# Node stage: per-bank handshakes between the key/value relation matmuls and their two PSUM evacuators

A Trainium2 kernel in raw Bass, reviewed for correctness before it was run.

## The reference

~~~python
import numpy as np
import jax
import jax.numpy as jnp
def _softmax(x, axis=-1):
    return jax.nn.softmax(x, axis=axis)
def _gelu(x):
    return jax.nn.gelu(x, approximate=True)
def _silu(x):
    return jax.nn.silu(x)
def _sigmoid(x):
    return jax.nn.sigmoid(x)
def _layernorm(x, axis=-1, eps=1e-05):
    m = jnp.mean(x, axis=axis, keepdims=True)
    v = jnp.var(x, axis=axis, keepdims=True)
    return (x - m) / jnp.sqrt(v + eps)
def _scatter_add(tgt, idx, src, axis=0):
    return tgt.at[idx].add(src)
def _segment_sum(src, seg, n):
    return jax.ops.segment_sum(src, seg, n)
kernel_name = 'mk_gnn_preln_d1_gnn_r8_7d2c9c'
def setup_inputs(seed: int=0):
    np.random.seed(seed)
    _w = jnp.asarray
    def _rec_inputs():
        import jax
        import jax.numpy as jnp
        _gk = jax.random.key(seed)
        x = -0.000202 + 1 * jax.random.normal(jax.random.fold_in(_gk, 1), (6250, 128), jnp.float32)
        src = jax.random.randint(jax.random.fold_in(_gk, 2), (100000,), 0, 6250, jnp.int32)
        dst = jnp.minimum((6250 * jax.random.uniform(jax.random.fold_in(_gk, 3), (100000,)) ** 2.0).astype(jnp.int32), 49999)
        _o = jnp.argsort(dst, stable=True)
        src = src[_o]
        dst = dst[_o]
        edge_type_8 = jax.random.randint(jax.random.fold_in(_gk, 12), (100000,), 0, 8, jnp.int32)
        node_type_8 = jax.random.randint(jax.random.fold_in(_gk, 13), (6250,), 0, 8, jnp.int32)
        return (x, src, dst, edge_type_8, node_type_8)
    x, src, dst, edge_type_8, node_type_8 = _rec_inputs()
    def _L0_gnn_setup():
        import jax, jax.numpy as jnp
        import numpy as np
        N = 6250
        E = 50000
        HID = 128
        H = 8
        HS = HID // H
        TN = 8
        R = 8
        L = 2
        OUT = 128
        EPS = 1e-05
        SQRT_D = float(np.sqrt(HS))
        def typed_linear(x, types, W):
            out = jnp.zeros((x.shape[0], W.shape[-1]), x.dtype)
            for t in range(W.shape[0]):
                out = out + jnp.where((types == t)[:, None], x @ W[t], 0.0)
            return out
        def rel_apply(h, etype, W):
            out = jnp.zeros_like(h)
            for r in range(W.shape[1]):
                out = out + jnp.where((etype == r)[:, None, None], jnp.einsum('ehi,hio->eho', h, W[:, r]), 0.0)
            return out
        def gt_layer(x, src, dst, ntype, etype, Wk, Wq, Wv, Wa, pri, Watt, Wmsg, skip, g, b):
            n = x.shape[0]
            k = typed_linear(x, ntype, Wk).reshape(n, H, HS)
            q = typed_linear(x, ntype, Wq).reshape(n, H, HS)
            v = typed_linear(x, ntype, Wv).reshape(n, H, HS)
            k_j, q_i, v_j = (k[src], q[dst], v[src])
            kw = rel_apply(k_j, etype, Watt)
            a = (kw * q_i).sum(-1) * pri[:, etype].T / SQRT_D
            amax = jax.ops.segment_max(a, dst, num_segments=n)
            ex = jnp.exp(a - amax[dst])
            den = jax.ops.segment_sum(ex, dst, num_segments=n)
            alpha = ex / (den[dst] + 1e-16)
            m = rel_apply(v_j, etype, Wmsg)
            agg = jax.ops.segment_sum(alpha[..., None] * m, dst, num_segments=n)
            out = jax.nn.silu(typed_linear(agg.reshape(n, HID), ntype, Wa))
            al = jax.nn.sigmoid(skip[ntype])[:, None]
            out = out * al + x * (1.0 - al)
            mu = out.mean(-1, keepdims=True)
            var = ((out - mu) ** 2).mean(-1, keepdims=True)
            return (out - mu) / jnp.sqrt(var + EPS) * g + b
        key = jax.random.key(seed)
        ks = jax.random.split(key, 12)
        s = 1.0 / np.sqrt(HID)
        sh = 1.0 / np.sqrt(HS)
        return {'x': jax.random.normal(ks[0], (N, HID), jnp.float32), 'edge_index': jax.random.randint(ks[1], (2, E), 0, N, dtype=jnp.int32), 'ntype': jax.random.randint(ks[2], (N,), 0, TN, dtype=jnp.int32), 'etype': jax.random.randint(ks[3], (E,), 0, R, dtype=jnp.int32), 'Wk': jax.random.normal(ks[4], (L, TN, HID, HID), jnp.float32) * s, 'Wq': jax.random.normal(ks[5], (L, TN, HID, HID), jnp.float32) * s, 'Wv': jax.random.normal(ks[6], (L, TN, HID, HID), jnp.float32) * s, 'Wa': jax.random.normal(ks[7], (L, TN, HID, HID), jnp.float32) * s, 'pri': jnp.ones((L, H, R), jnp.float32), 'Watt': jax.random.normal(ks[8], (L, H, R, HS, HS), jnp.float32) * sh, 'Wmsg': jax.random.normal(ks[9], (L, H, R, HS, HS), jnp.float32) * sh, 'skip': jnp.ones((L, TN), jnp.float32), 'ln_g': jnp.ones((L, HID), jnp.float32), 'ln_b': jnp.zeros((L, HID), jnp.float32), 'Wff': jax.random.normal(ks[10], (HID, OUT), jnp.float32) * s, 'bff': jnp.zeros((OUT,), jnp.float32)}
    _L0_gnn_all = _L0_gnn_setup()
    _L0_gnn_in = {k: v for k, v in _L0_gnn_all.items() if k in ('Wk', 'Wq', 'Wv', 'Wa', 'pri', 'Watt', 'Wmsg', 'skip', 'ln_g', 'ln_b', 'Wff', 'bff')}
    del _L0_gnn_all
    return {'x': x, 'src': src, 'dst': dst, 'edge_type_8': edge_type_8, 'node_type_8': node_type_8, 'L0_gnn_Wk': _L0_gnn_in['Wk'], 'L0_gnn_Wq': _L0_gnn_in['Wq'], 'L0_gnn_Wv': _L0_gnn_in['Wv'], 'L0_gnn_Wa': _L0_gnn_in['Wa'], 'L0_gnn_pri': _L0_gnn_in['pri'], 'L0_gnn_Watt': _L0_gnn_in['Watt'], 'L0_gnn_Wmsg': _L0_gnn_in['Wmsg'], 'L0_gnn_skip': _L0_gnn_in['skip'], 'L0_gnn_ln_g': _L0_gnn_in['ln_g'], 'L0_gnn_ln_b': _L0_gnn_in['ln_b'], 'L0_gnn_Wff': _L0_gnn_in['Wff'], 'L0_gnn_bff': _L0_gnn_in['bff']}
def reference(x, src, dst, edge_type_8, node_type_8, L0_gnn_Wk, L0_gnn_Wq, L0_gnn_Wv, L0_gnn_Wa, L0_gnn_pri, L0_gnn_Watt, L0_gnn_Wmsg, L0_gnn_skip, L0_gnn_ln_g, L0_gnn_ln_b, L0_gnn_Wff, L0_gnn_bff):
    import jax
    import jax.numpy as jnp
    def _L0_gnn_ref(x, edge_index, ntype, etype, Wk, Wq, Wv, Wa, pri, Watt, Wmsg, skip, ln_g, ln_b, Wff, bff):
        import jax, jax.numpy as jnp
        import numpy as np
        N = 6250
        E = 50000
        HID = 128
        H = 8
        HS = HID // H
        TN = 8
        R = 8
        L = 2
        OUT = 128
        EPS = 1e-05
        SQRT_D = float(np.sqrt(HS))
        def typed_linear(x, types, W):
            out = jnp.zeros((x.shape[0], W.shape[-1]), x.dtype)
            for t in range(W.shape[0]):
                out = out + jnp.where((types == t)[:, None], x @ W[t], 0.0)
            return out
        def rel_apply(h, etype, W):
            out = jnp.zeros_like(h)
            for r in range(W.shape[1]):
                out = out + jnp.where((etype == r)[:, None, None], jnp.einsum('ehi,hio->eho', h, W[:, r]), 0.0)
            return out
        def gt_layer(x, src, dst, ntype, etype, Wk, Wq, Wv, Wa, pri, Watt, Wmsg, skip, g, b):
            n = x.shape[0]
            k = typed_linear(x, ntype, Wk).reshape(n, H, HS)
            q = typed_linear(x, ntype, Wq).reshape(n, H, HS)
            v = typed_linear(x, ntype, Wv).reshape(n, H, HS)
            k_j, q_i, v_j = (k[src], q[dst], v[src])
            kw = rel_apply(k_j, etype, Watt)
            a = (kw * q_i).sum(-1) * pri[:, etype].T / SQRT_D
            amax = jax.ops.segment_max(a, dst, num_segments=n)
            ex = jnp.exp(a - amax[dst])
            den = jax.ops.segment_sum(ex, dst, num_segments=n)
            alpha = ex / (den[dst] + 1e-16)
            m = rel_apply(v_j, etype, Wmsg)
            agg = jax.ops.segment_sum(alpha[..., None] * m, dst, num_segments=n)
            out = jax.nn.silu(typed_linear(agg.reshape(n, HID), ntype, Wa))
            al = jax.nn.sigmoid(skip[ntype])[:, None]
            out = out * al + x * (1.0 - al)
            mu = out.mean(-1, keepdims=True)
            var = ((out - mu) ** 2).mean(-1, keepdims=True)
            return (out - mu) / jnp.sqrt(var + EPS) * g + b
        src, dst = (edge_index[0], edge_index[1])
        emb = x
        for l in range(L):
            emb = gt_layer(emb, src, dst, ntype, etype, Wk[l], Wq[l], Wv[l], Wa[l], pri[l], Watt[l], Wmsg[l], skip[l], ln_g[l], ln_b[l])
        return emb @ Wff + bff
    edge_index = jnp.stack([src, dst])
    h = jnp.maximum(_layernorm(x, axis=-1), 0.0)
    x = x + _L0_gnn_ref(h, edge_index, node_type_8, edge_type_8, L0_gnn_Wk, L0_gnn_Wq, L0_gnn_Wv, L0_gnn_Wa, L0_gnn_pri, L0_gnn_Watt, L0_gnn_Wmsg, L0_gnn_skip, L0_gnn_ln_g, L0_gnn_ln_b, L0_gnn_Wff, L0_gnn_bff)
    return x
_drawn_inputs = setup_inputs
def setup_inputs(seed=0):
    import zlib
    import numpy as np
    out = dict(_drawn_inputs(seed))
    spreads = {'L0_gnn_pri': (1.0, 0.2),
     'L0_gnn_skip': (1.0, 0.2),
     'L0_gnn_ln_g': (1.0, 0.2),
     'L0_gnn_ln_b': (0.0, 0.1),
     'L0_gnn_bff': (0.0, 0.1)}
    factors = {}
    for name, (base, spread) in spreads.items():
        noise = np.random.default_rng([zlib.crc32(name.encode()), seed]).standard_normal(out[name].shape)
        drawn = base * np.exp(spread * noise) if base else spread * noise
        out[name] = jnp.asarray(drawn.astype(out[name].dtype))
    for name, factor in factors.items():
        out[name] = (out[name] * factor).astype(out[name].dtype)
    return out
~~~

## The kernel before

This version passed the check below.

Parts that the change does not touch are left out, as marked.

~~~python
import concourse.bass as bass
from concourse import mybir
from contextlib import ExitStack
F32 = mybir.dt.float32
BF16 = mybir.dt.bfloat16
I32 = mybir.dt.int32
ALU = mybir.AluOpType
ACT = mybir.ActivationFunctionType
AX = mybir.AxisListType
P = 128
N = 6250
E = 100000
D = 128
H = 8
HS = D // H
TN = 8
R = 8
L = 2
NT = 50
NP = NT * P
TT = N // P + TN
AWAY = 1e6
G = 14
GH = G * H
B = 56
U = 3
T = B * G
EP = T * P
Q = 112
K7 = T // Q
W = K7 * P
NB = 16
BIG = 1e30
EPS = 1e-5
NOWHERE = 200
# ... lines 36 to 44 left out
def constants(nc, sb, sem, weights):
# ... lines 46 to 63 left out
    with nc.sbuf_tensor("iota_i", [P, P], I32) as iota_i, nc.Block() as block:
# ... lines 65 to 101 left out
def edge_lists(nc, c, sem, x, ntype, dst, src, etype, edge_dst, edge_key, unsorted, tab, scratch, weights):
    full = E // W
    rest = E - full * W
    EVEN = 96
    s = Signals(sem, "lists")
    with ExitStack() as st:
        sb = lambda n, sh, d=F32: st.enter_context(nc.sbuf_tensor(n, sh, d))
        pb = lambda n, sh: st.enter_context(nc.psum_tensor(n, sh, F32))
        dsts, srcs, rels, prev = (sb(f"l_{n}", [Q, W], I32) for n in ("dst", "src", "rel", "prev"))
        lead = sb("l_lead", [1, 1], I32)
        falls, count, one = sb("l_falls", [Q, W]), sb("l_count", [Q, 1]), sb("l_one", [Q, 1])
        type_row, type_f, kind_of = sb("l_type_row", [NT, P], I32), sb("l_type_f", [NT, P]), sb("l_kind_of", [P, NT])
        one_of = sb("l_one_of", [P, TN, NT])
# ... lines 115 to 126 left out
        with nc.Block() as block:
# ... lines 128 to 149 left out
            def _(dve):
                v = nc.vector
                k = [0]
                def then(ins):
                    k[0] += 1
                    ins.then_inc(s["order"], 1)
                    dve.wait_ge(s["order"], k[0])
                def per_kind(a):
# ... lines 158 to 217 left out
                then(v.tensor_tensor(falls[:, :], prev[:, :], dsts[:, :], ALU.is_gt))
                v.reduce_sum(count[:, :], falls[:, :], axis=AX.X).then_inc(s["counted"], 1)
                then(v.tensor_copy(tile_n[:, :], c["row"][:, 0:TT]))
                then(v.tensor_tensor(reached[:, :, :], tile_n[:, :].rearrange("p (t o) -> p t o", o=1).to_broadcast([P, TT, TN]),
# ... lines 222 to 234 left out
            def _(pe):
# ... lines 236 to 243 left out
                for i in range(NT):
                    ins = t.matmul(ps_id[:, 0:2 * TT], tab["at_place"][:, i, :], numbers[:, i, :, :].rearrange("p a t -> p (a t)"),
                                   start=i == 0, stop=i == NT - 1)
                ins.then_inc(s["pe"], 1)
                pe.wait_ge(s["filled"], 7)
                pe.wait_ge(s["counted"], 1)
                t.matmul(ps[:, :], count[:, :], one[:, :], start=True, stop=True).then_inc(s["summed"], 1)
            @block.scalar
            def _(act):
# ... lines 253 to 270 left out
def edge_sort(nc, c, sem, edge_dst, edge_key, unsorted, slots):
    s = Signals(sem, "sort")
    C1, C2 = 10, 6
    with ExitStack() as st:
        sb = lambda n, sh, d=F32: st.enter_context(nc.sbuf_tensor(f"s_{n}", sh, d))
        dst, key = sb("dst", [P, T], I32), sb("key", [P, T], I32)
        dstf, number = sb("dstf", [P, T]), sb("number", [P, T])
        after, diag, same = sb("after", [P, P]), sb("diag", [P, P]), sb("same", [P, P])
        zero, count, run = sb("zero", [P, NT]), sb("count", [P, NT]), sb("run", [P, NT])
        col, rank, total, held, place = (sb(n, [P, 1]) for n in ("col", "rank", "total", "held", "place"))
        idx, key_c, to, to1 = (sb(n, [P, 1], I32) for n in ("idx", "key_c", "to", "to1"))
        ps = st.enter_context(nc.psum_tensor("s_ps", [P, P], F32))
        ps1 = st.enter_context(nc.psum_tensor("s_ps1", [P, 1], F32))
# ... lines 284 to 289 left out
        with nc.Block() as block:
            @block.sync
            def _(sp):
                with where_unsorted(sp):
# ... lines 294 to 297 left out
                    sp.wait_ge(s["put"], 16 * T)
                    sp.dma_start(count[:, :], by_node).then_inc(s["loaded"], 16)
                    sp.wait_ge(s["dv"], 4 + T * C1 + 3)
                    sp.dma_start(by_node, run[:, :]).then_inc(s["slots"], 16)
                    sp.wait_ge(s["slots"], 32)
            @block.vector
            def _(dve):
                v = nc.vector
                def chain(at):
                    k = [0]
                    def then(ins, wait=True):
                        k[0] += 1
                        ins.then_inc(s["dv"], 1)
                        if wait:
                            dve.wait_ge(s["dv"], at + k[0])
                    return then
                with where_unsorted(dve):
# ... lines 315 to 336 left out
                    dve.wait_ge(s["loaded"], 48)
                    then(v.tensor_tensor_scan(run[:, :], count[:, :], count[:, :], 0.0, ALU.add, ALU.max))
                    dve.wait_ge(s["pe"], T + 1)
                    then(v.tensor_scalar(run[:, :], run[:, :], ps1[:, 0:1], None, ALU.add))
                    then(v.tensor_tensor(run[:, :], run[:, :], count[:, :], ALU.subtract))
                    with dve.Fori(0, T) as t:
                        dve.wait_ge(s["go"], (t + T) * 3 + 2)
# ... lines 344 to 394 left out
def edge_tables(nc, c, sem, x, edge_dst, edge_key, tab, scratch):
    s = Signals(sem, "tables")
    with ExitStack() as st:
        sb = lambda n, sh, d=F32: st.enter_context(nc.sbuf_tensor(n, sh, d))
# ... lines 399 to 416 left out
        ps_t = [st.enter_context(nc.psum_tensor(f"e_ps_t{u}", [P, K7 + 1, P], F32)) for u in range(2)]
        ps_h = st.enter_context(nc.psum_tensor("e_ps_h", [P, NT], F32))
        ps_s = st.enter_context(nc.psum_tensor("e_ps_s", [P, 256], F32))
        ps_slot = st.enter_context(nc.psum_tensor("e_ps_slot", [P, 512], F32))
        LOADS = 2
        TL = TT // LOADS
        x_in = [s[f"x_in{n}"] for n in range(LOADS)]
        HALF = B // 2
        tiles_of = lambda a: a.rearrange("p (q k) -> p k q", k=K7)
        with nc.Block() as block:
            @block.sync
            def _(sp):
# ... lines 429 to 451 left out
                for n in range(LOADS):
                    part = slice(n * TL, (n + 1) * TL)
                    sp.wait_ge(x_in[n], 16 * TL)
                    sp.dma_start(scratch["rows"][n * TL * P:(n + 1) * TL * P, :].rearrange("(t p) d -> p t d", p=P), tab["x"][:, part, :]).then_inc(s["stored"], 16)
# ... lines 456 to 458 left out
            def _(dve):
                v = nc.vector
                n = [0]
                def did(ins):
                    ins.then_inc(s["dv"], 1)
                    n[0] += 1
                def then(ins):
                    did(ins)
                    dve.wait_ge(s["dv"], n[0])
                dve.wait_ge(s["loaded"], 48)
# ... lines 469 to 543 left out
            def _(pe):
# ... lines 545 to 553 left out
                t.matmul(ps_h[:, :], zero_b[:, :], zero_b[:, 0:NT], start=True, stop=False)
                def count(b, u):
                    pe.wait_ge(s["hot"], b * 2 + 2)
                    for g in range(G):
                        last = t.matmul(ps_h[:, :], hot_lo[u][:, :, g], hot_hi[u][:, :, g], start=False, stop=False)
                    last.then_inc(s["counted"], 1)
                with pe.Fori(0, HALF) as i:
                    count(i * 2, 0)
                    count(i * 2 + 1, 1)
                t.matmul(ps_h[:, :], zero_b[:, :], zero_b[:, 0:NT], start=False, stop=True).then_inc(s["counted"], 1)
                pe.wait_ge(s["dv"], 16)
# ... lines 565 to 583 left out
FLAG_STEPS = (10, 20, 30, 40)
def node_stage(nc, c, s, own, spent, l, tab, scratch, acc, weights, out):
    first, last = l == 0, l == L
    KV, NQ, AG = 3, 3, 8
    ABOUT = 4
    GROUPS = -(-NT // ABOUT)
    HALF_R = R * 2 * HS
    kv_put, q_put, ag_in = own["kv_put"], own["q_put"], own["ag_in"]
    def count(signals, at, times):
        turns = len(signals)
        before = l if signals is not ag_in else l - 1
        return 16 * (before * len(range(at % turns, TT, turns)) + times)
    with ExitStack() as st:
        sb = lambda n, sh, d=F32: st.enter_context(nc.sbuf_tensor(f"n{l}_{n}", sh, d))
        pb = lambda n, sh: st.enter_context(nc.psum_tensor(f"n{l}_{n}", sh, F32))
# ... lines 599 to 604 left out
        if first:
            off = sb("off", [P, TT])
        xr = tab["x"] if first else sb("xr", [P, TT, D]) if last else None
        if not first:
            al, by_type, gates = sb("al", [P, TT]), sb("by_type", [P, TT, TN]), sb("gates", [P, TN])
# ... lines 610 to 616 left out
        if not last:
# ... lines 618 to 621 left out
            q_sb = [sb(f"q_sb{u}", [P, D]) for u in range(NQ)]
            kv = [sb(f"kv{u}", [P, R, 2, D]) for u in range(KV)]
        else:
            wff, bff = sb("wff", [P, D]), sb("bff", [P, D])
            gain_in, shift_in = sb("gain_in", [P, D]), sb("shift_in", [P, D])
# ... lines 627 to 634 left out
        with nc.Block(no_gpsimd_drain=True) as block:
            @block.sync
            def _(sp):
# ... lines 638 to 640 left out
                if not first:
                    a_d = scratch["agg"].rearrange("(p t) d -> p t d", t=NT)
                    for k in range(GROUPS):
                        n = min(ABOUT, NT - k * ABOUT)
                        sp.wait_ge(s["agg_a" if k % 2 else "agg_v"], k // 2 + 1)
                        load(a_d[:, k * ABOUT:k * ABOUT + n, :], agg[:, k * ABOUT:k * ABOUT + n, :], s["agg_out"])
                if last:
# ... lines 648 to 653 left out
            def _(dve):
# ... lines 655 to 678 left out
                def kind(i, ahead):
                    four = regs[i // 4 % 3]
                    if ahead and i % 4 == 0:
                        dve.reg_load(four, tab["tile_type"][0:1, i:i + 4])
                    return dve.snap(four[i % 4], min_val=0, max_val=TN - 1)
# ... lines 684 to 688 left out
                        dve.wait_ge(s["qkv"], i - 2)
                    v.tensor_copy(w_of[i % 3][:, :, :], w_all[:, bass.ds(k, 1), :, :].rearrange("p o a d -> p (o a) d")).then_inc(s["w_of"], 1)
                def linear_of(i):
                    k = kind(i, True)
                    if i == 0:
                        dve.wait_ge(c["w_in"], 16 * (3 + 4 * min(l, L - 1) + l // L))
                    if i >= 3:
                        dve.wait_ge(s["lin"], i - 2)
                    v.tensor_copy(wa[i % 3][:, :], wa_all[:, bass.ds(k, 1), :].rearrange("p o d -> p (o d)")).then_inc(s["wa_of"], 1)
                def residual(i):
                    v.tensor_tensor(h[:, i, :], h[:, i, :], gain_in[:, :], ALU.mult).then_inc(s["h_gain"], 1)
                    dve.wait_ge(s["h_gain"], i + 1)
                    v.tensor_tensor(h[:, i, :], h[:, i, :], shift_in[:, :], ALU.add).then_inc(s["h_shift"], 1)
                def gate(i):
                    u = i % 2
                    dve.wait_ge(s["silu"], i + 1)
                    if last:
                        dve.wait_ge(s["h_shift"], i + 1)
                    v.tensor_tensor(act_out[u][:, :], act_out[u][:, :], h[:, i, :], ALU.subtract).then_inc(s["differ"], 1)
                def mix(i):
                    u = i % 2
                    dve.wait_ge(s["differ"], i + 1)
                    v.scalar_tensor_tensor(out=h[:, i, :], in0=act_out[u][:, :], scalar=al[:, i:i + 1], in1=h[:, i, :],
                                           op0=ALU.mult, op1=ALU.add).then_inc(s["mix"], 1)
                def statistics(i):
                    u = i % 2
                    if not first:
                        dve.wait_ge(s["mix"], i + 1)
                    if i >= 2:
                        dve.wait_ge(s["mean_var"], i - 1)
                    v.bn_stats(stats[u][:, :], xr[:, i, 0:D] if first else h[:, i, :]).then_inc(s["stats"], 1)
                def moments(i):
                    dve.wait_ge(s["stats"], i + 1)
                    v.bn_aggr(mean_var[:, i, :], stats[i % 2][:, :]).then_inc(s["mean_var"], 1)
                def variances(k):
                    four = slice(4 * k, 4 * k + 4)
                    dve.wait_ge(s["mean_var"], 4 * k + 4)
                    v.tensor_scalar(var[:, four], mean_var[:, four, 1], EPS, None, ALU.add).then_inc(s["var"], 1)
                def inverses(k):
                    four = slice(4 * k, 4 * k + 4)
                    dve.wait_ge(s["root"], k + 1)
                    v.reciprocal(rstd[:, four], var[:, four]).then_inc(s["rstd"], 1)
                    if first:
                        dve.wait_ge(s["rstd"], k + 1)
                        v.scalar_tensor_tensor(out=off[:, four], in0=mean_var[:, four, 0], scalar=-1.0, in1=rstd[:, four],
                                               op0=ALU.mult, op1=ALU.mult).then_inc(s["off"], 1)
                def normalise(i):
                    dve.wait_ge(s["rstd"], i // 4 + 1)
                    v.tensor_scalar(h[:, i, :], h[:, i, :], mean_var[:, i, 0:1], rstd[:, i:i + 1],
                                    ALU.subtract, ALU.mult).then_inc(s["norm"], 1)
                def flags(k):
                    part = slice(k * B // 4, (k + 1) * B // 4)
                    of, ranks = tab["seam"][:, part, :], tab["ranks"][:, part, :]
                    v.memset(of[:, :, 0:P + 1:P], 0.0).then_inc(s["flag_ends"], 1)
                    v.tensor_tensor(of[:, :, 1:P], ranks[:, :, 1:P], ranks[:, :, 0:P - 1], ALU.subtract).then_inc(s["flag_steps"], 1)
                    dve.wait_ge(s["flag_steps"], k + 1)
                    v.tensor_scalar(of[:, :, 1:P], of[:, :, 1:P], -BIG, None, ALU.mult).then_inc(s["flag_ends"], 1)
                def rows_out(i, q):
                    if q == 2:
                        dve.wait_ge(s["rel"], i + 1)
                        if i >= KV:
                            dve.wait_ge(kv_put[i % KV], count(kv_put, i, i // KV))
                    v.tensor_copy(kv[i % KV][:, :, :, q * 32:(q + 1) * 32].rearrange("p r a f -> p a r f"),
                                  wide[:, q, :].rearrange("p (a r f) -> p a r f", a=2, r=R)).then_inc(s["kv_v"], 1)
                def result(i):
                    if i == 0:
                        dve.wait_ge(s["xr"], 16)
                    dve.wait_ge(s["y_ps"], i + 1)
                    if i >= NQ:
                        dve.wait_ge(q_put[i % NQ], count(q_put, i, i // NQ))
                    dve.wait_ge(s["biased"], i + 1)
                    v.tensor_tensor(y[i % NQ][:, :], ps_out[:, 0:D], xr[:, i, 0:D], ALU.add).then_inc(s["y"], 1)
                def biased(i):
                    if i == 0:
                        dve.wait_ge(s["xr"], 16)
                    v.tensor_tensor(xr[:, i, 0:D], xr[:, i, 0:D], bff[:, :], ALU.add).then_inc(s["biased"], 1)
                def step(i):
                    if last and real(i):
                        result(i)
                    if real(i + 10) and not first:
                        linear_of(i + 10)
                    if real(i + 2) and not last:
                        weights_of(i + 2)
                    if last and real(i + 9):
                        residual(i + 9)
                    if real(i + 8) and not first:
                        gate(i + 8)
                    if last and real(i + 1):
                        biased(i + 1)
                    if real(i) and not last:
                        rows_out(i, 2)
                        rows_out(i, 3)
                    if first and i in FLAG_STEPS:
                        flags(FLAG_STEPS.index(i))
                    if real(i + 8) and not first:
                        mix(i + 8)
                    if real(i + 3) and (i + 3) % 4 == 0:
                        inverses((i + 3) // 4)
                    if real(i + 3) and not first:
                        normalise(i + 3)
                    if real(i + 8):
                        statistics(i + 8)
                    if real(i + 8):
                        moments(i + 8)
                        if (i + 8) % 4 == 3:
                            variances((i + 8) // 4)
                over(step)
            @block.scalar
            def _(act):
                a = nc.scalar
                if not first:
                    for k in range(1, GROUPS, 2):
                        n = min(ABOUT, NT - k * ABOUT)
                        act.wait_ge(s["sums_t"], k + 1)
                        a.activation(agg[:, k * ABOUT:k * ABOUT + n, :].rearrange("p g d -> p (g d)"), wide[:, k % 4, 0:n * D], ACT.Copy).then_inc(s["agg_a"], 1)
                    a.activation(gates[:, :], skip[:, :], ACT.Sigmoid).then_inc(s["gates"], 1)
                def sums_turned(i):
                    act.wait_ge(s["ag_ps"], i + 1)
                    if i >= 2:
                        act.wait_ge(s["lin"], i - 1)
                    a.activation(ag_t[i % 2][:, :], ps_ag[:, 0:P], ACT.Copy).then_inc(s["ag_t"], 1)
                def silu(i):
                    act.wait_ge(s["lin"], i + 1)
                    if i >= 2:
                        act.wait_ge(s["mix"], i - 1)
                    a.activation(act_out[i % 2][:, :], ps_lin[:, 0:D], ACT.Silu).then_inc(s["silu"], 1)
                def root(k):
                    four = slice(4 * k, 4 * k + 4)
                    act.wait_ge(s["var"], k + 1)
                    a.activation(var[:, four], var[:, four], ACT.Sqrt).then_inc(s["root"], 1)
                def normed(i):
                    act.wait_ge(s["off"], i // 4 + 1)
                    a.activation(h[:, i, :], xr[:, i, 0:D], ACT.Relu, bias=off[:, i:i + 1], scale=rstd[:, i:i + 1]).then_inc(s["norm"], 1)
                def rows_turned(i):
                    act.wait_ge(s["turn"], i + 1)
                    if i >= 2:
                        act.wait_ge(s["y_ps" if last else "qkv"], i - 1)
                    if first:
                        ins = a.activation(ht[i % 2][:, :], ps_turn[:, 0:P], ACT.Copy)
                    else:
                        ins = a.activation(ht[i % 2][:, :], ps_turn[:, 0:P], ACT.Identity, bias=shift[:, 0:1], scale=gain[:, 0:1])
                    ins.then_inc(s["ht"], 1)
                def rows_out(i, q):
                    if q == 0:
                        act.wait_ge(s["rel"], i + 1)
                        if i >= KV:
                            act.wait_ge(kv_put[i % KV], count(kv_put, i, i // KV))
                    a.activation(kv[i % KV][:, :, :, q * 32:(q + 1) * 32].rearrange("p r a f -> p a r f"),
                                 wide[:, q, :].rearrange("p (a r f) -> p a r f", a=2, r=R), ACT.Copy).then_inc(s["kv_a"], 1)
                def projected(i):
                    act.wait_ge(s["qkv"], i + 1)
                    if i >= 2:
                        act.wait_ge(s["rel"], i - 1)
                    a.activation(kv_t[i % 2][:, :, :], pairs(ps_out), ACT.Copy).then_inc(s["kv_t"], 1)
                def queries_out(i):
                    if i >= NQ:
                        act.wait_ge(q_put[i % NQ], count(q_put, i, i // NQ))
                    act.wait_ge(s["qkv"], i + 1)
                    a.activation(q_sb[i % NQ][:, :], ps_out[:, 2 * P:3 * P], ACT.Copy).then_inc(s["q_sb"], 1)
                def step(i):
                    if real(i) and not last:
                        rows_out(i, 0)
                        rows_out(i, 1)
                    if real(i + 1) and not last:
                        projected(i + 1)
                        queries_out(i + 1)
                    if real(i + 2):
                        rows_turned(i + 2)
                    if real(i + 4) and (i + 4) % 4 == 0:
                        root((i + 4) // 4)
                    if real(i + 3) and first:
                        normed(i + 3)
                    if real(i + 9) and not first:
                        silu(i + 9)
                    if real(i + 10) and not first:
                        sums_turned(i + 10)
                over(step)
            @block.tensor
            def _(pe):
                t = nc.tensor
                if not first:
                    for k in range(GROUPS):
                        if k >= 4:
                            pe.wait_ge(s["agg_a" if k % 2 else "agg_v"], k // 2 - 1)
                        for g in range(min(ABOUT, NT - k * ABOUT)):
                            at = (k * ABOUT + g) * P
                            ins = t.transpose(wide[:, k % 4, g * P:(g + 1) * P], acc[:, at:at + P], c["ident"][:, :])
                        ins.then_inc(s["sums_t"], 1)
                def turn_sums(i):
                    pe.wait_ge(ag_in[i % AG], count(ag_in, i, i // AG + 1))
                    if i >= 1:
                        pe.wait_ge(s["ag_t"], i)
                    t.transpose(ps_ag[:, 0:P], ag[i % AG][:, :], c["ident"][:, :]).then_inc(s["ag_ps"], 1)
                def linear(i):
                    pe.wait_ge(s["ag_t"], i + 1)
                    pe.wait_ge(s["wa_of"], i + 1)
                    if i >= 1:
                        pe.wait_ge(s["silu"], i)
                    t.matmul(ps_lin[:, 0:D], ag_t[i % 2][:, :], wa[i % 3][:, :], start=True, stop=True).then_inc(s["lin"], 1)
                def turn_rows(i):
                    pe.wait_ge(s["norm"], i + 1)
                    if i >= 1:
                        pe.wait_ge(s["ht"], i)
                    t.transpose(ps_turn[:, 0:P], h[:, i, :], c["ident"][:, :]).then_inc(s["turn"], 1)
                def project(i):
                    pe.wait_ge(s["ht"], i + 1)
                    pe.wait_ge(s["w_of"], i + 1)
                    if i >= 1:
                        pe.wait_ge(s["kv_t"], i)
                        pe.wait_ge(s["q_sb"], i)
                    w = w_of[i % 3]
                    t.matmul(ps_out[:, 0:P], w[:, 0, :], ht[i % 2][:, :], start=True, stop=True)
                    t.matmul(ps_out[:, P:2 * P], w[:, 1, :], ht[i % 2][:, :], start=True, stop=True)
                    t.matmul(ps_out[:, 2 * P:3 * P], ht[i % 2][:, :], w[:, 2, :], start=True, stop=True).then_inc(s["qkv"], 1)
                def relate(i):
                    pe.wait_ge(s["kv_t"], i + 1)
                    if i == 0:
                        pe.wait_ge(s["built"], 1)
                        if not first:
                            pe.wait_ge(s["agg_v"], -(-GROUPS // 2))
                            pe.wait_ge(s["agg_a"], GROUPS // 2)
                    else:
                        pe.wait_ge(s["kv_a"], 2 * i)
                        pe.wait_ge(s["kv_v"], 2 * i)
                    for k in range(2):
                        for q in range(4):
                            at = slice(q * 32, (q + 1) * 32)
                            ins = t.matmul(wide[:, q, k * HALF_R:(k + 1) * HALF_R], kv_t[i % 2][at, k, :],
                                           bd[k][at, :, :].rearrange("p r f -> p (r f)"), start=True, stop=True)
                    ins.then_inc(s["rel"], 1)
                def finish(i):
                    pe.wait_ge(s["ht"], i + 1)
                    if i >= 1:
                        pe.wait_ge(s["y"], i)
                    t.matmul(ps_out[:, 0:D], ht[i % 2][:, :], wff[:, :], start=True, stop=True).then_inc(s["y_ps"], 1)
                def step(i):
                    if real(i) and not last:
                        relate(i)
                    if real(i + 1) and not last:
                        project(i + 1)
                    if real(i + 9) and not first:
                        linear(i + 9)
                    if real(i + 2):
                        turn_rows(i + 2)
                    if real(i + 10) and not first:
                        turn_sums(i + 10)
                    if real(i + 1) and last:
                        finish(i + 1)
                over(step)
            @block.gpsimd
            def _(pool):
                g = nc.gpsimd
                at = lambda ap, i: bass.IndirectOffsetOnAxis(ap=ap[:, i:i + 1], axis=0)
                def gather(i):
                    if i == 0:
                        pool.wait_ge(s["blank"], AG)
                        pool.wait_ge(s["agg_out"], 16 * GROUPS)
                    if i >= AG:
                        pool.wait_ge(s["ag_ps"], i - AG + 1)
                    g.indirect_dma_start(out=ag[i % AG][:, :], out_offset=None, in_=scratch["agg"][:, :], in_offset=at(tab["sum_row"], i),
                                         bounds_check=NP - 1, oob_is_err=False).then_inc(ag_in[i % AG], 16)
                def put_q(i):
                    pool.wait_ge(s["q_sb"], i + 1)
                    g.indirect_dma_start(out=scratch["q"][:, :], out_offset=at(tab["slot"], i), in_=q_sb[i % NQ][:, :], in_offset=None,
                                         bounds_check=NP - 1, oob_is_err=False).then_inc(q_put[i % NQ], 16)
                def put_kv(i):
                    pool.wait_ge(s["kv_a"], 2 * i + 2)
                    pool.wait_ge(s["kv_v"], 2 * i + 2)
                    g.indirect_dma_start(out=scratch["kv"].rearrange("(n r) d -> n (r d)", r=R), out_offset=at(tab["id"], i),
                                         in_=kv[i % KV][:, :, :, :].rearrange("p r a d -> p (r a d)"), in_offset=None,
                                         bounds_check=N - 1, oob_is_err=False).then_inc(kv_put[i % KV], 16)
                def put_out(i):
                    pool.wait_ge(s["y"], i + 1)
                    g.indirect_dma_start(out=out[:, :], out_offset=at(tab["id"], i), in_=y[i % NQ][:, :], in_offset=None,
                                         bounds_check=N - 1, oob_is_err=False).then_inc(q_put[i % NQ], 16)
                if not first:
                    for i in range(AG - 1):
                        gather(i)
                def step(i):
                    if real(i + 9 + AG) and not first:
                        gather(i + 9 + AG)
                    if real(i):
                        if last:
                            put_out(i)
                        else:
                            put_kv(i)
                    if real(i + 1) and not last:
                        put_q(i + 1)
                over(step)
                for u in range(NQ):
                    pool.wait_ge(q_put[u], count(q_put, u, len(range(u, TT, NQ))))
                if not last:
                    for u in range(KV):
                        pool.wait_ge(kv_put[u], count(kv_put, u, len(range(u, TT, KV))))
FOUR = 4
EDGE_TILES = -(-E // P)
SIZES = (G,) * (B - 1) + (EDGE_TILES - (B - 1) * G,)
BATCHES = len(SIZES)
FIRST = tuple(sum(SIZES[:b]) for b in range(BATCHES + 1))
FOURS = tuple(tuple(range(g, min(g + FOUR, n)) for g in range(0, n, FOUR)) for n in SIZES)
GROUP = tuple(sum(len(fours) for fours in FOURS[:b]) for b in range(BATCHES + 1))
UNTIL = tuple(FIRST[b] + four[-1] + 1 for b in range(BATCHES) for four in FOURS[b])
def edge_stage(nc, c, s, rows_in, spent, l, tab, scratch, acc, weights):
    q_in = [s[f"q_in{u}"] for u in range(2)]
    ranks_in = [s[f"ranks_in{u}"] for u in range(2)]
    EARLY = 8
    with ExitStack() as st:
        sb = lambda n, sh, d=F32: st.enter_context(nc.sbuf_tensor(f"g{l}_{n}", sh, d))
        pb = lambda n, sh: st.enter_context(nc.psum_tensor(f"g{l}_{n}", sh, F32))
# ... lines 998 to 1025 left out
        def in_flight(b):
            return tuple(b - n if 0 <= b - n < BATCHES else None for n in range(3))
        def loaded(b, late):
            return 16 * sum(max(n - EARLY, 0) if late else min(n, EARLY) for n in SIZES[b % U:b + 1:U])
        def windows(engine, regs, b, g):
            if g == 0:
# ... lines 1032 to 1034 left out
        with nc.Block(no_gpsimd_drain=True) as block:
# ... lines 1036 to 1056 left out
            def _(pool):
                g_ = nc.gpsimd
                def batch(b):
                    for g in range(SIZES[b]):
                        if g % FOUR == 0 and b >= U:
                            pool.wait_ge(s["sums"], GROUP[b - U] + g // FOUR + 1)
                        at = FIRST[b] + g
# ... lines 1064 to 1067 left out
            def _(dve):
# ... lines 1069 to 1163 left out
                def step(b):
                    new, mid, old = in_flight(b)
                    has = lambda batch, k: batch is not None and k < len(FOURS[batch])
                    if has(new, 0):
                        products(new, 0)
# ... lines 1169 to 1202 left out
            def _(act):
                a = nc.scalar
                regs = [act.alloc_register(f"act_window{l}_{k}") for k in range(G)]
                def means(b, k):
                    q = GROUP[b] + k
                    for n, g in enumerate(FOURS[b][k]):
# ... lines 1209 to 1211 left out
                        if tile == 0:
                            act.wait_ge(s["zeroed"], 4)
                        else:
                            act.wait_ge(s["copied"], tile)
                        a.activation(acc[:, bass.ds(w + 1, P - 1)], ps_sum[q % 2][:, n, 1:P], ACT.Copy).then_inc(s["copied"], 1)
# ... lines 1217 to 1231 left out
                def step(b):
                    new, mid, old = in_flight(b)
                    has = lambda batch, k: batch is not None and k < len(FOURS[batch])
                    if mid is not None:
                        act.wait_ge(s["shifted"], mid + 1)
# ... lines 1237 to 1264 left out
            def _(pe):
                t = nc.tensor
                def sums(b, k):
# ... lines 1268 to 1273 left out
                    for n, g in enumerate(FOURS[b][k]):
                        ins = t.matmul(ps_sum[q % 2][:, n, :], rows[b % U][:, g, D:2 * D], hot[b % U][:, g, :], start=True, stop=True)
                    ins.then_inc(s["sums"], 1)
                def turn(b, k):
                    q = GROUP[b] + k
                    if q >= 2:
                        pe.wait_ge(s["turned"], q - 1)
                    for n, g in enumerate(FOURS[b][k]):
                        ins = t.transpose(ps_hot[q % 2][:, n, :], hot_t[b % 2][:, g, :], c["ident"][:, :])
                    ins.then_inc(s["turned_ps"], 1)
                def spread(b, k):
                    q = GROUP[b] + k
# ... lines 1286 to 1290 left out
                    for n, g in enumerate(FOURS[b][k]):
                        ins = t.matmul(ps_q[q % 2][:, n, :], hot_t[b % 2][:, g, :], qw[b % 2][:, g, :], start=True, stop=True)
                    ins.then_inc(s["spread"], 1)
                def step(b):
                    new, mid, old = in_flight(b)
                    has = lambda batch, k: batch is not None and k < len(FOURS[batch])
                    for k in range(2):
                        if has(new, k):
# ... lines 1299 to 1332 left out
CHAIN = 16
def gnn(nc: bass.Bass, x, src, dst, edge_type_8, node_type_8, Wk, Wq, Wv, Wa, pri, Watt, Wmsg, skip, ln_g, ln_b,
# ... lines 1335 to 1337 left out
    dram = lambda n, sh, d=F32: nc.dram_tensor(n, sh, d, kind="Internal").ap()
# ... lines 1339 to 1342 left out
    with ExitStack() as st:
        sb = lambda n, s, d=F32: st.enter_context(nc.sbuf_tensor(n, s, d))
        sem = lambda n: st.enter_context(nc.semaphore(n))
# ... lines 1346 to 1354 left out
        tab["x"] = early.enter_context(nc.sbuf_tensor("node_x", [P, TT, D], F32))
        tab["ranks"] = early.enter_context(nc.sbuf_tensor("tile_ranks", [GH, B, P], BF16))
        places = ExitStack()
        tab["row_b"] = places.enter_context(nc.sbuf_tensor("row_b", [P, P], BF16))
        tab["at_place"] = places.enter_context(nc.sbuf_tensor("at_place", [P, NT, P], BF16))
        tab["in_tile"] = places.enter_context(nc.sbuf_tensor("in_tile", [P, NT, TT], BF16))
# ... lines 1361 to 1363 left out
        places.close()
        own = lambda name, count: [sem(f"{name}{k}") for k in range(count)]
        put = dict(kv_put=own("nodes_kv_put", 3), q_put=own("nodes_q_put", 3), ag_in=own("nodes_ag_in", 8))
        nodes, edges = Signals(sem, "nodes"), Signals(sem, "edges")
        acc = None
# ... lines 1369 to 1375 left out
_INS = ["x", "src", "dst", "edge_type_8", "node_type_8"] + ["L0_gnn_" + n for n in (
    "Wk", "Wq", "Wv", "Wa", "pri", "Watt", "Wmsg", "skip", "ln_g", "ln_b", "Wff", "bff")]
def kernel(**inputs):
# ... lines 1379 to 1383 left out
    for name in _INS:
        a = _np.ascontiguousarray(inputs[name])
        arrays[f"in_{name}"] = a
        args.append(nc.dram_tensor(f"in_{name}", a.shape, mybir.dt.from_np(a.dtype), kind="ExternalInput").ap())
    out = nc.dram_tensor("out_nodes", (N, D), F32, kind="ExternalOutput").ap()
# ... lines 1389 to 1392 left out
~~~

## The change

The relation matmuls of a node tile fill four PSUM banks of `wide`; ScalarE empties banks 0 and 1, VectorE banks 2 and 3. Until now one signal covered all four banks, and the next tile waited for all of them to be empty. The change signals each bank when its two matmuls are done, through `rel_a` and `rel_v`, and lets each bank be refilled once its own copy has finished. The banks are visited in the order 2, 0, 1, 3, so evacuation starts early on both engines and the last `rel_v` increment still marks the end of the tile.

~~~diff
--- before.py
+++ after.py
@@ -743,12 +743,11 @@
                     v.tensor_tensor(of[:, :, 1:P], ranks[:, :, 1:P], ranks[:, :, 0:P - 1], ALU.subtract).then_inc(s["flag_steps"], 1)
                     dve.wait_ge(s["flag_steps"], k + 1)
                     v.tensor_scalar(of[:, :, 1:P], of[:, :, 1:P], -BIG, None, ALU.mult).then_inc(s["flag_ends"], 1)
                 def rows_out(i, q):
-                    if q == 2:
-                        dve.wait_ge(s["rel"], i + 1)
-                        if i >= KV:
-                            dve.wait_ge(kv_put[i % KV], count(kv_put, i, i // KV))
+                    dve.wait_ge(s["rel_v"], 2 * i + q - 1)
+                    if q == 2 and i >= KV:
+                        dve.wait_ge(kv_put[i % KV], count(kv_put, i, i // KV))
                     v.tensor_copy(kv[i % KV][:, :, :, q * 32:(q + 1) * 32].rearrange("p r a f -> p a r f"),
                                   wide[:, q, :].rearrange("p (a r f) -> p a r f", a=2, r=R)).then_inc(s["kv_v"], 1)
                 def result(i):
                     if i == 0:
@@ -828,18 +827,17 @@
                     else:
                         ins = a.activation(ht[i % 2][:, :], ps_turn[:, 0:P], ACT.Identity, bias=shift[:, 0:1], scale=gain[:, 0:1])
                     ins.then_inc(s["ht"], 1)
                 def rows_out(i, q):
-                    if q == 0:
-                        act.wait_ge(s["rel"], i + 1)
-                        if i >= KV:
-                            act.wait_ge(kv_put[i % KV], count(kv_put, i, i // KV))
+                    act.wait_ge(s["rel_a"], 2 * i + q + 1)
+                    if q == 0 and i >= KV:
+                        act.wait_ge(kv_put[i % KV], count(kv_put, i, i // KV))
                     a.activation(kv[i % KV][:, :, :, q * 32:(q + 1) * 32].rearrange("p r a f -> p a r f"),
                                  wide[:, q, :].rearrange("p (a r f) -> p a r f", a=2, r=R), ACT.Copy).then_inc(s["kv_a"], 1)
                 def projected(i):
                     act.wait_ge(s["qkv"], i + 1)
                     if i >= 2:
-                        act.wait_ge(s["rel"], i - 1)
+                        act.wait_ge(s["rel_v"], 2 * (i - 1))
                     a.activation(kv_t[i % 2][:, :, :], pairs(ps_out), ACT.Copy).then_inc(s["kv_t"], 1)
                 def queries_out(i):
                     if i >= NQ:
                         act.wait_ge(q_put[i % NQ], count(q_put, i, i // NQ))
@@ -906,17 +904,16 @@
                         pe.wait_ge(s["built"], 1)
                         if not first:
                             pe.wait_ge(s["agg_v"], -(-GROUPS // 2))
                             pe.wait_ge(s["agg_a"], GROUPS // 2)
-                    else:
-                        pe.wait_ge(s["kv_a"], 2 * i)
-                        pe.wait_ge(s["kv_v"], 2 * i)
-                    for k in range(2):
-                        for q in range(4):
-                            at = slice(q * 32, (q + 1) * 32)
+                    for q in (2, 0, 1, 3):
+                        if i >= 1:
+                            pe.wait_ge(s["kv_a" if q < 2 else "kv_v"], 2 * (i - 1) + q % 2 + 1)
+                        at = slice(q * 32, (q + 1) * 32)
+                        for k in range(2):
                             ins = t.matmul(wide[:, q, k * HALF_R:(k + 1) * HALF_R], kv_t[i % 2][at, k, :],
                                            bd[k][at, :, :].rearrange("p r f -> p (r f)"), start=True, stop=True)
-                    ins.then_inc(s["rel"], 1)
+                        ins.then_inc(s["rel_a" if q < 2 else "rel_v"], 1)
                 def finish(i):
                     pe.wait_ge(s["ht"], i + 1)
                     if i >= 1:
                         pe.wait_ge(s["y"], i)
~~~

## The check

The check is the build for the chip, then a run in the instruction-level simulator with its race detector on. The run must end, and the outputs must be finite and agree with the reference within bounds. The ways it can end:

A. it passes
B. a data race: two accesses to the same memory (SBUF, PSUM or DRAM) that nothing orders, a PSUM bank conflict among them
C. a semaphore race: a wait that different increments can meet, or an increment or clear that is not ordered with a wait and can change what the wait sees
D. deadlock or hang: instructions wait on each other for ever, whether the build finds the cycle, the simulator stops, or the run times out
E. NaN or inf turns up in an output or on the way
F. wrong values: finite, but they differ from the reference by more than the check allows
G. a read of memory that was never written or still holds another tile's data, or an access out of bounds
H. the build refuses the kernel: no space, an operand or instruction that the hardware rules do not allow, or a check of the builder such as low-precision accumulation
I. the chip stops the program with an error

## The review, before the run

`relate`, `rows_out` and `projected` run only for l = 0 and l = 1, with TT = 48 + 8 = 56 tiles each.

**Matmul to evacuation.**
- `ins.then_inc(...)` now sits inside `for q`, after both `k` matmuls, so each bank gives one increment.
- With order (2, 0, 1, 3), tile i raises `rel_a` to 2i+1 after bank 0 and 2i+2 after bank 1. ScalarE waits for `2 * i + q + 1`, the same values.
- `rel_v` reaches 2i+1 after bank 2 and 2i+2 after bank 3. VectorE waits for `2 * i + q - 1`, which for q = 2, 3 gives the same values.
- Only PE increments either semaphore, in program order, up to 112. No other increment can meet these waits.

**Evacuation to refill.**
- PE waits for `2 * (i - 1) + q % 2 + 1` on `kv_a` or `kv_v`.
- For i = 1 this is 1 for banks 0 and 2, and 2 for banks 1 and 3. These are the copies of tile 0 from that bank, because each engine runs its lower q first.
- At i = 0 the branch with `built`, `agg_v` and `agg_a` remains, so the turned sums have left `wide` before the first write.

**PSUM banks.** `HALF_R` is 256, so one q is 512 fp32, a whole 2 KiB bank. PE may now write one bank while ScalarE or VectorE reads another. The Trainium skill's PSUM page allows this on different banks. The aggregate transposes already overlap their evacuation that way through `wide[:, k % 4, ...]`. Each bank still gets k = 0 then k = 1, both with `start=True` on disjoint columns, so the written-bits evolve as before. Each row tile q keeps its own bank, so row tiles do not meet in one.

**`kv_t` reuse, the place that deserves the least trust.** `projected(i)` overwrites `kv_t[i % 2]`, which all eight matmuls of `relate(i - 2)` read. It waits for `rel_v` at 2(i−1) = 2(i−2)+2, the increment after bank 3. Bank 3 is last in the order and matmuls complete in issue order, so banks 2, 0 and 1 are covered. The old code also relied on the last matmul to stand for the earlier ones. Had bank 1 been last, this wait would leave a race.

**`kv` buffers.** The `kv_put` wait still precedes each engine's first write (q == 0, q == 2), and the second write follows on the same engine. `put_kv` still requires 2i+2 on both `kv_a` and `kv_v`.

**Ordering lost in passing.**
- After bank 1, ScalarE no longer knows that `kv_v` has reached 2i. Its other writes have their own waits: `ht` on `qkv`, `ag_t` on `lin`, `act_out` on `mix`, `var` on `var`, `h` on `off`, `q_sb` on `q_put`.
- VectorE after bank 3 knows that `kv_a` reached 2i, because PE waited for it at bank 1. Only the bank 3 wait stands between its two copies.

**Deadlock.** PE's refill waits in `relate(i)` need only the copies of tile i−1, issued in step i−1. The `rel_a` and `rel_v` waits of ScalarE and VectorE in step i need only matmuls of `relate(i)` or earlier. Each new wait is equal to or weaker than the one it replaces, so no new cycle appears.

**Semaphores and build.** One name becomes two. `Signals` appears to make semaphores by name, and the visible lists leave room for one more. No remaining `rel` wait shows in the visible code. The clear between stages is in omitted lines; it should cover the whole `Signals` object, and Block boundaries separate it from these waits. A leftover or a hand-listed clear is the main residual risk.

**Numerics, shapes.** Operands, dtypes and slices are unchanged; only the order of independent matmuls moves.

Chances: A 93%, B 2.5%, C 1.5%, D 1%, E 0.3%, F 0.7%, G 0.3%, H 0.5%, I 0.2%.

Forecast: A

## The result

The version passed the check. It also gave the right result on a Trainium2 chip.

## Which parts matter

Each of these was run through the same check:

- the change without its part at lines 747 to 750 (from `if q == 2:`) of the kernel before: deadlocked ("DeadlockException: Deadlock detected! / simulate(): machine quiescent with 43 timeline(s) still parked — deadlock: /   core 0 I-1208: parked on SemWait { wait: SyncWait { sync_type: semaphore, id: 160, ant_name: Some("nodes_rel"), wait_mode: sem_ge_imm, wait_value: Some(1), wait_reg: None }, receive_overhead_ns: 7 }")
- the change without its part at lines 832 to 835 (from `if q == 0:`) of the kernel before: deadlocked ("DeadlockException: Deadlock detected! / simulate(): machine quiescent with 15 timeline(s) still parked — deadlock: /   core 0 I-1226: parked on SemWait { wait: SyncWait { sync_type: semaphore, id: 160, ant_name: Some("nodes_rel_v"), wait_mode: sem_ge_imm, wait_value: Some(3), wait_reg: None }, receive_overhead_ns: 7 }")
- the change without its part at lines 910 to 918 (from `else:`) of the kernel before: deadlocked ("DeadlockException: Deadlock detected! / simulate(): machine quiescent with 13 timeline(s) still parked — deadlock: /   core 0 I-1208: parked on SemWait { wait: SyncWait { sync_type: semaphore, id: 160, ant_name: Some("nodes_rel_v"), wait_mode: sem_ge_imm, wait_value: Some(1), wait_reg: None }, receive_overhead_ns: 7 }")

## Why

The version passes because the two new signals carry the same counts on both sides, and every reuse of memory that the change touches still has a wait or an engine's own order in front of it.

**Matmul to copy.** In `relate(i)` each bank gets both its `k` matmuls, then `ins.then_inc(s["rel_a" if q < 2 else "rel_v"], 1)`. With `for q in (2, 0, 1, 3)`, `rel_a` becomes 2i+1 after bank 0 and 2i+2 after bank 1, which is what `2 * i + q + 1` asks for. `rel_v` becomes 2i+1 after bank 2 and 2i+2 after bank 3, which is `2 * i + q - 1`.

The runs with a part left out show that producer and consumers have to change together.
- Without the VectorE part, a wait for `nodes_rel` at 1 stays parked. That is `i + 1` for tile 0, and nothing increments `rel` any more.
- Without the PE part, the reverse happens: `nodes_rel_v` at 1 is bank 2 of tile 0, and PE still raises `rel` in place of `rel_a` and `rel_v`.
- Without the ScalarE part, the printed waiter is VectorE at `nodes_rel_v` 3, which is bank 2 of tile 1. By code order, ScalarE stands at the old `rel` wait of `rows_out(0, 0)`, before `projected(1)` in the same step. PE's `relate(1)` begins with `pe.wait_ge(s["kv_t"], i + 1)`, which needs `projected(1)`, and VectorE waits for that `relate(1)`. Only the VectorE wait is printed; the rest of this chain is read from the code.

**Copy to refill.** Before writing bank q of tile i, PE waits for `2 * (i - 1) + q % 2 + 1`. For banks 2 and 3 of tile 1 that is `kv_v` 1 and 2, the two copies of tile 0. This wait matters most for VectorE's banks. Without its `+ 1`, bank 2 could be rewritten while VectorE still copied it (not run). ScalarE's banks have a second guard: the `kv_t` wait at the head of `relate(i)` is met by `projected(i)`, which ScalarE issues after both of its copies of tile i−1.

**Different banks at once.** `HALF_R` is 8·2·16 = 256, so the two matmuls of one q fill 512 fp32, one 2 KiB bank. PE may now write one bank while another is read, but it never writes the bank being read. In `relate`, each bank is written by one row tile.

**`kv_t` reuse.** `projected(i)` overwrites what `relate(i - 2)` read. Its wait `2 * (i - 1)` on `rel_v` is met by bank 3, the last bank of that tile. Two other lines order it as well. ScalarE has already passed `rows_out(i - 1, 1)`, which waits for bank 1 of `relate(i - 1)`, and PE reaches that bank after all of `relate(i - 2)`. The wait `act.wait_ge(s["qkv"], i + 1)` needs `project(i)`, which PE issues after `relate(i - 1)`.

**Output rows.** The `kv_put` wait still precedes each engine's first write to a `kv` buffer, at q == 0 and q == 2. `put_kv` still waits for both copy counts at 2i+2.

**Not settled.** No run tried another bank order or an off-by-one in the refill count. The change in `projected` was not left out by itself. The allocation of `wide` and the clearing of the signals are in omitted lines; for them only the pass and the chip result speak.

## On a chip

The check's race detector looks for PSUM bank conflicts, but a simulator pass does not by itself show that matmuls in flight meet no other access in one bank and quadrant on silicon; the Trainium skill's PSUM page says that the hardware does not arbitrate there but raises an error and loses data. For this version that question is closed as far as one chip result goes, since it gave the right result on a Trainium2 chip.

## The review in hindsight

The forecast was right. The deciding step was counting both directions per bank: `rel_a` and `rel_v` against `2 * i + q + 1` and `2 * i + q - 1`, then the refill wait against the copies of the tile before. The three deadlocked runs agree with the fill pairing; they do not test the refill wait.

One step is flawed. On `kv_t` the review says "Had bank 1 been last, this wait would leave a race." It looked at the `rel_v` wait alone. In ScalarE's `step`, `projected(i + 1)` follows `rows_out(i, 1)`, whose `rel_a` wait already lies past the whole of `relate(i - 1)`. The `qkv` wait does the same, because `project(i + 1)` follows `relate(i)` on PE. So the place named as least trustworthy was guarded three times, and the bank order did not decide it. The VectorE banks, where `kv_v` is the guard that the visible code offers against an early refill, deserved that attention more.

## What to carry to other kernels

When one semaphore is split into several, check that the producer and every consumer moved together: here, leaving out any one of three parts left an engine waiting for a count that nothing raised. Then write the value of each semaphore after every increment of one trip and compare it with each wait, in both the fill and the refill direction. Keep PE off a PSUM bank that another engine is reading or writing, since the PSUM page says the hardware does not arbitrate.
